# LSTM recurrence: the cell state moves from the SBUF gate tiles to PSUM, with a ScalarE copy back for the next step

A Trainium2 kernel in raw Bass, reviewed for correctness before it was run.

## The reference

~~~python
import numpy as np
import jax
import jax.numpy as jnp
def _softmax(x, axis=-1):
    return jax.nn.softmax(x, axis=axis)
def _gelu(x):
    return jax.nn.gelu(x, approximate=True)
def _silu(x):
    return jax.nn.silu(x)
def _sigmoid(x):
    return jax.nn.sigmoid(x)
def _layernorm(x, axis=-1, eps=1e-05):
    m = jnp.mean(x, axis=axis, keepdims=True)
    v = jnp.var(x, axis=axis, keepdims=True)
    return (x - m) / jnp.sqrt(v + eps)
def _scatter_add(tgt, idx, src, axis=0):
    return tgt.at[idx].add(src)
def _segment_sum(src, seg, n):
    return jax.ops.segment_sum(src, seg, n)
kernel_name = 'mk_cond_resid_d2_seqx_r4_f5b6bb'
def setup_inputs(seed: int=0):
    np.random.seed(seed)
    _w = jnp.asarray
    def _rec_inputs():
        import jax
        import jax.numpy as jnp
        _rk = jax.random.key(seed)
        x = -0.000125 + 0.9999 * jax.random.normal(jax.random.fold_in(_rk, 1), (16, 256, 256), jnp.float32)
        _lenS = 256 - jax.random.randint(jax.random.fold_in(_rk, 7), (16,), 0, max(1, 256 // 4) + 1, jnp.int32)
        _lenS2 = 256 - jax.random.randint(jax.random.fold_in(_rk, 8), (16,), 0, max(1, 256 // 4) + 1, jnp.int32)
        cond_1024 = -0.00493535 + 1.00056 * jax.random.normal(jax.random.fold_in(_rk, 11), (16, 256), jnp.float32)
        return (x, cond_1024)
    x, cond_1024 = _rec_inputs()
    def _L0_cond_setup():
        import jax, jax.numpy as jnp
        import numpy as np
        import math
        D = 256
        H = 256
        key = jax.random.key(seed)
        k1, k2, k3, k4 = jax.random.split(key, 4)
        x = jax.random.normal(k1, (64, 128, D), dtype=jnp.float32)
        h0 = jax.random.normal(k2, (64, H), dtype=jnp.float32)
        Wx = jax.random.normal(k3, (D, 4 * H), dtype=jnp.float32) / math.sqrt(D)
        Wh = jax.random.normal(k4, (H, 4 * H), dtype=jnp.float32) / math.sqrt(H)
        b = jnp.zeros((4 * H,), dtype=jnp.float32)
        return {'x': x, 'h0': h0, 'Wx': Wx, 'Wh': Wh, 'b': b}
    _L0_cond_all = _L0_cond_setup()
    _L0_cond_in = {k: v for k, v in _L0_cond_all.items() if k in ('Wx', 'Wh', 'b')}
    del _L0_cond_all
    def _L1_cond_setup():
        import jax, jax.numpy as jnp
        import numpy as np
        RANK = 8
        LN_EPS = 1e-05
        key = jax.random.key(seed)
        ks = jax.random.split(key, 8)
        B, T, D = (16, 256, 256)
        A = 256
        I = 256
        OUT = D * RANK * 4
        s = 0.02
        return {'x': jax.random.normal(ks[0], (B, T, D), jnp.float32), 'ada_emb': jax.random.normal(ks[1], (B, A), jnp.float32), 'base_up': jax.random.normal(ks[2], (D, D), jnp.float32) * s, 'base_down': jax.random.normal(ks[3], (D, D), jnp.float32) * s, 'ln_gamma': jnp.ones((A,), jnp.float32), 'ln_beta': jnp.zeros((A,), jnp.float32), 'W1': jax.random.normal(ks[4], (A, I), jnp.float32) / np.sqrt(A), 'bias1': jnp.zeros((I,), jnp.float32), 'W2': jax.random.normal(ks[5], (I, OUT), jnp.float32) / np.sqrt(I), 'bias2': jnp.zeros((OUT,), jnp.float32)}
    _L1_cond_all = _L1_cond_setup()
    _L1_cond_in = {k: v for k, v in _L1_cond_all.items() if k in ('base_up', 'base_down', 'ln_gamma', 'ln_beta', 'W1', 'bias1', 'W2', 'bias2')}
    del _L1_cond_all
    return {'x': x, 'cond_1024': cond_1024, 'L0_cond_Wx': _L0_cond_in['Wx'], 'L0_cond_Wh': _L0_cond_in['Wh'], 'L0_cond_b': _L0_cond_in['b'], 'L1_cond_base_up': _L1_cond_in['base_up'], 'L1_cond_base_down': _L1_cond_in['base_down'], 'L1_cond_ln_gamma': _L1_cond_in['ln_gamma'], 'L1_cond_ln_beta': _L1_cond_in['ln_beta'], 'L1_cond_W1': _L1_cond_in['W1'], 'L1_cond_bias1': _L1_cond_in['bias1'], 'L1_cond_W2': _L1_cond_in['W2'], 'L1_cond_bias2': _L1_cond_in['bias2']}
def reference(x, cond_1024, L0_cond_Wx, L0_cond_Wh, L0_cond_b, L1_cond_base_up, L1_cond_base_down, L1_cond_ln_gamma, L1_cond_ln_beta, L1_cond_W1, L1_cond_bias1, L1_cond_W2, L1_cond_bias2):
    import jax
    import jax.numpy as jnp
    def _L0_cond_ref(x, h0, Wx, Wh, b):
        import jax, jax.numpy as jnp
        import numpy as np
        import math
        D = 256
        H = 256
        xz = jnp.einsum('ntd,dk->ntk', x, Wx) + b
        c0 = jnp.zeros_like(h0)
        def step(carry, xz_t):
            prev_h, prev_c = carry
            z = xz_t + prev_h @ Wh
            ai, af, ao, ag = jnp.split(z, 4, axis=1)
            i = jax.nn.sigmoid(ai)
            f = jax.nn.sigmoid(af)
            o = jax.nn.sigmoid(ao)
            g = jnp.tanh(ag)
            next_c = f * prev_c + i * g
            next_h = o * jnp.tanh(next_c)
            return ((next_h, next_c), next_h)
        _, hs = jax.lax.scan(step, (h0, c0), jnp.swapaxes(xz, 0, 1))
        return jnp.swapaxes(hs, 0, 1)
    def _L1_cond_ref(x, ada_emb, base_up, base_down, ln_gamma, ln_beta, W1, bias1, W2, bias2):
        import jax, jax.numpy as jnp
        import numpy as np
        RANK = 8
        LN_EPS = 1e-05
        B, T, D = x.shape
        R = RANK
        mu = jnp.mean(ada_emb, axis=-1, keepdims=True)
        var = jnp.mean(jnp.square(ada_emb - mu), axis=-1, keepdims=True)
        c = (ada_emb - mu) / jnp.sqrt(var + LN_EPS) * ln_gamma + ln_beta
        h = jax.nn.gelu(c @ W1 + bias1, approximate=False)
        w = h @ W2 + bias2
        a1, b1, a2, b2 = [t.reshape(B, D, R) for t in jnp.split(w, 4, axis=-1)]
        u = jnp.einsum('btd,bdr->btr', x, a2)
        mid = jnp.einsum('btd,dl->btl', x, base_down) + jnp.einsum('btr,blr->btl', u, b2)
        mid = jax.nn.gelu(mid, approximate=False)
        v = jnp.einsum('blr,btl->btr', b1, mid)
        out = jnp.einsum('btl,kl->btk', mid, base_up) + jnp.einsum('bkr,btr->btk', a1, v)
        return x + out
    x = x + _L0_cond_ref(x, cond_1024, L0_cond_Wx, L0_cond_Wh, L0_cond_b)
    x = x + _L1_cond_ref(x, cond_1024, L1_cond_base_up, L1_cond_base_down, L1_cond_ln_gamma, L1_cond_ln_beta, L1_cond_W1, L1_cond_bias1, L1_cond_W2, L1_cond_bias2)
    return x
_drawn_inputs = setup_inputs
def setup_inputs(seed=0):
    import zlib
    import numpy as np
    out = dict(_drawn_inputs(seed))
    spreads = {'L0_cond_b': (0.0, 0.1),
     'L1_cond_ln_gamma': (1.0, 0.2),
     'L1_cond_ln_beta': (0.0, 0.1),
     'L1_cond_bias1': (0.0, 0.1),
     'L1_cond_bias2': (0.0, 0.1)}
    factors = {'L1_cond_base_up': 4.036, 'L1_cond_base_down': 3.93}
    for name, (base, spread) in spreads.items():
        noise = np.random.default_rng([zlib.crc32(name.encode()), seed]).standard_normal(out[name].shape)
        drawn = base * np.exp(spread * noise) if base else spread * noise
        out[name] = jnp.asarray(drawn.astype(out[name].dtype))
    for name, factor in factors.items():
        out[name] = (out[name] * factor).astype(out[name].dtype)
    return out
~~~

## The kernel before

This version passed the check below.

Parts that the change does not touch are left out, as marked.

~~~python
from contextlib import ExitStack
import concourse.bass as bass
from concourse import mybir
F32 = mybir.dt.float32
ALU = mybir.AluOpType
ACT = mybir.ActivationFunctionType
AX = mybir.AxisListType
B, T, D, H = 16, 256, 256, 256
G = 4
P = 128
NQ, NM, C = 4, 2, 32
TB = 8
NBLK = T // TB
RANK = 8
GC = 3 * C
OC = NM * C
ZW = NM * GC + OC
OG = NM
XQ = NQ
XW = G * H // XQ
LN_EPS = 1e-5
QUARTERS = (2, 1, 3, 0)
W_FIRST = 7
W_COLS = D * RANK // NQ
W_HALF = W_COLS // 2
EARLY = 2
W_PLACED = 16 * NQ
N_PIECES = 8
PIECES = ((0, 0, 0, 2, 2, 4, 5, 7, 8), (0, 1, 2, 3, 4, 5, 6, 7, 8), (0, 1, 2, 3, 4, 5, 6, 7, 8))
EVACUATE_AT = (1, 3, 5, 7)
N_X = 4
WARM_UP = 4
def lstm_adapter(nc, x, cond, Wx, Wh, b, base_up, base_down, gamma, beta, W1, bias1, W2, bias2, out):
    ctx = ExitStack()
    with ctx:
        def sb(name, shape):
            return ctx.enter_context(nc.sbuf_tensor(name, shape, F32))
        def psum(name):
            return ctx.enter_context(nc.psum_tensor(name, [P, 512], F32))
        def sem(name):
            return ctx.enter_context(nc.semaphore(name))
        ident = sb("ident", [P, P])
        zeros = sb("zeros", [P, P])
        ones = sb("ones", [P, P])
        gelu_0 = sb("gelu_0", [1, 1])
        own_row = sb("own_row", [P, B])
        neg_half = sb("neg_half", [B, 1])
        b_row = sb("b_row", [1, G * H])
        wx = sb("wx", [P, NM, G * H])
        wh = sb("wh", [P, NM, G * H])
        b_all = sb("b_all", [P, G * H])
        down = sb("down", [P, NM, D])
        up_raw = sb("up_raw", [P, NM, D])
        up_t = sb("up_t", [P, 2, D])
        a1_t = sb("a1_t", [P, D])
        b2_t = sb("b2_t", [P, D])
        b1_w = sb("b1_w", [P, 2, P])
        a2_w = sb("a2_w", [P, NM, P])
        c_in = sb("c_in", [B, D])
        c_gamma = sb("c_gamma", [B, D])
        c_beta = sb("c_beta", [B, D])
        c_mid = sb("c_mid", [B, D])
        c_sq = sb("c_sq", [B, D])
        c_norm = sb("c_norm", [B, D])
        c_stat = sb("c_stat", [B, 5])
        c_t = sb("c_t", [P, 2, B])
        w1 = sb("w1", [P, 2, D])
        b1_col = sb("b1_col", [P, 2])
        hid = sb("hid", [P, 2, B])
        w2_tiles = [sb(f"w2_{n}", [P, 2, D * RANK]) for n in range(3)]
        w2 = {q: w2_tiles[n % 3] for n, q in enumerate(QUARTERS)}
        w_bias = sb("w_bias", [P, 4, W_COLS])
        w_nat = [sb(f"w_nat{i}", [P, RANK, W_COLS // RANK]) for i in range(2)]
        w_tmp = sb("w_tmp", [P, 2, D])
        x_nat = [sb(f"x_nat{i}", [P, D]) for i in range(2)]
        x_t = [sb(f"x_t{i}", [P, NM, P]) for i in range(N_X)]
        proj = [sb(f"proj{i}", [P, G * H]) for i in range(2)]
        seed = [sb(f"seed{i}", [P, TB, ZW]) for i in range(2)]
        h_first = sb("h_first", [P, NM, B])
        gates = [[sb(f"gates{i}_{m}", [P, 4 * B]) for m in range(NM)] for i in range(2)]
        gate_o = sb("gate_o", [P, NM * B])
        prod = [sb(f"prod{m}", [P, 2 * B]) for m in range(NM)]
        h_t = [sb(f"h_t{i}", [P, NM, TB, 32]) for i in range(2)]
        xp = [sb(f"xp{i}", [P, NM, P]) for i in range(2)]
        xp_early = [sb(f"xp_early{i}", [P, NM, P]) for i in range(EARLY)]
        lanes = range(2)
        u_own = [sb(f"u_own{i}", [P, P]) for i in lanes]
        v_own = [sb(f"v_own{i}", [P, P]) for i in lanes]
        act_t = [sb(f"act_t{i}", [P, 2, P]) for i in lanes]
        y_t = sb("y_t", [P, NM, P])
        y_nat = [[sb(f"y_nat{lane}_{i}", [P, D]) for i in range(2)] for lane in lanes]
        z_bank = [psum(f"z{m}") for m in range(NM)]
        o_bank = psum("z_o")
        aux = psum("aux")
        out_bank = psum("out_bank")
        x_bank = [psum(f"x_bank{i}") for i in range(2)]
        tanc_bank = psum("tanc")
        tanc = [tanc_bank[:, 0:B], o_bank[:, 2 * OC:2 * OC + B]]
        zt = [z_bank[m][:, GC:2 * GC] for m in range(NM)]
        zt_o = o_bank[:, OC:2 * OC]
        mid_bank, up_bank = (aux, x_bank[0]), (out_bank, x_bank[1])
        consts_made = sem("consts_made")
        zeroed = sem("zeroed")
        w_loaded = {n: sem(f"{n}_loaded") for n in
                    ("wx_if", "wx_og", "wh", "b", "down", "up", "ln", "cond", "w1")}
        w2_loaded = [sem(f"w2_loaded{q}") for q in range(4)]
        w_bias_zeroed, w_bias_loaded = sem("w_bias_zeroed"), sem("w_bias_loaded")
        w_placed = [sem(f"w_placed{q}") for q in range(4)]
        wx_ready, wh_ready = sem("wx_ready"), sem("wh_ready")
        b_psum = sem("b_psum")
        b_ready = sem("b_ready")
        bits_set = sem("bits_set")
        seeds_zeroed = sem("seeds_zeroed")
        h0_psum = sem("h0_psum")
        ln_step, ln_pow = sem("ln_step"), sem("ln_pow")
        cond_t_psum, cond_t_ready = sem("cond_t_psum"), sem("cond_t_ready")
        hidden_psum, hidden_ready = sem("hidden_psum"), sem("hidden_ready")
        up_psum, up_ready = sem("up_psum"), sem("up_ready")
        w_psum, w_biased = sem("w_psum"), sem("w_biased")
        wt_psum, wt_ready = sem("wt_psum"), sem("wt_ready")
        x_loaded = [sem(f"x_loaded{i}") for i in range(2)]
        xt_psum, xt_ready = sem("xt_psum"), sem("xt_ready")
        xz_psum, xz_ready = sem("xz_psum"), sem("xz_ready")
        seed_loaded = [sem(f"seed_loaded{i}") for i in range(2)]
        both = range(NM)
        seeded = [sem(f"seeded{m}") for m in both]
        seeded_o, zo_ready = sem("seeded_o"), sem("zo_ready")
        z_ready = [sem(f"z_ready{m}") for m in both]
        gates_ready = [sem(f"gates_ready{m}") for m in both]
        prod_ready = [sem(f"prod_ready{m}") for m in both]
        cell_ready = [sem(f"cell_ready{m}") for m in both]
        tanc_ready = [sem(f"tanc_ready{m}") for m in both]
        turned = [sem(f"turned{m}") for m in both]
        turned_o = sem("turned_o")
        ht_ready = [sem(f"ht_ready{m}") for m in both]
        xp_ready = sem("xp_ready")
        u_psum, u_ready = ([sem(f"{n}{i}") for i in lanes] for n in ("u_psum", "u_ready"))
        mid_psum, act_ready = ([sem(f"{n}{i}") for i in lanes] for n in ("mid_psum", "act_ready"))
        v_psum, v_ready = ([sem(f"{n}{i}") for i in lanes] for n in ("v_psum", "v_ready"))
        out_psum, y_ready = ([sem(f"{n}{i}") for i in lanes] for n in ("out_psum", "y_ready"))
        y_psum, y_copied = ([sem(f"{n}{i}") for i in lanes] for n in ("y_psum", "y_copied"))
        stored = [[sem(f"stored{lane}_{i}") for i in range(2)] for lane in lanes]
        block = ctx.enter_context(nc.Block())
        def gate_cols(t, gate):
            quadrants = t[:, :].rearrange("p (j n) -> p j n", n=ZW)
            if gate == 2:
                return quadrants[:, :, NM * GC:ZW].rearrange("p j (m c) -> p m j c", c=C)
            place = {0: 0, 1: 1, 3: 2}[gate]
            return quadrants[:, :, 0:NM * GC].rearrange("p j (m g c) -> p g m j c", m=NM, c=C)[:, place]
        class Blk:
            def __init__(self, it, par, shift=0):
                self.k = it * 2 + par + shift
                self.par, self.turn, self.p = self.k % 2, self.k // 2, par
            def plus(self, n):
                return Blk(0, 0, self.k + n)
            def at_least(self, n):
                return self.k >= n
            def exists(self):
                return 0 <= self.k < NBLK
        def schedule(one_block):
            for pair in range(NBLK // 2):
                for par in range(2):
                    one_block(Blk(pair, par), pair < NBLK // 2 - 1)
        class Job:
            def __init__(self, blk, lane):
                self.blk, self.lane = blk, lane
                self.seq = blk.plus(-EARLY) if lane == 0 else blk
                self.xp = xp[blk.par] if lane == 0 else xp_early[blk.k]
        def follower(k):
            return Job(k.plus(-1), 0) if k.at_least(EARLY + 1) else None
        def early(k):
            n = k.k - (NBLK - 2)
            return Job(Blk(0, 0, n), 1) if 0 <= n < EARLY else None
        def deferred(k):
            return k.plus(-1).k < NBLK - 2
        end = Blk(NBLK // 2, 0)
        last = follower(end)
        @block.sync
        def _(sp):
            def load_x(f):
                first = f.k * TB
                if f.at_least(2):
                    sp.wait_ge(xt_psum, f.k - 1)
                sp.dma_start(x_nat[f.par][:, :], x[:, first:first + TB, :]).then_inc(x_loaded[f.par], 16)
            def load_seed(f):
                consumed = f.k * TB - TB
# ... lines 187 to 237 left out
                if not k.at_least(1):
                    load_w2(QUARTERS[2])
                done = follower(k.plus(-1))
                if done and done.seq.exists():
                    store_y(done)
                if early(k):
                    store_y(early(k))
            schedule(one_block)
            store_y(follower(Blk(NBLK // 2 - 1, 1)))
            store_y(last)
            for lane, jobs in enumerate((NBLK - EARLY, EARLY)):
                for i in range(2):
                    sp.wait_ge(stored[lane][i], 16 * ((jobs + 1 - i) // 2))
        @block.scalar
        def _(act):
            act.wait_ge(zeroed, 1)
            act.activation(gelu_0[:, :], zeros[0:1, 0:1], ACT.Gelu)
            def evacuate_x(f):
                act.wait_ge(xt_psum, f.k + 1)
                if f.at_least(N_X):
                    act.wait_ge(xp_ready, (f.k - N_X + 1) * 2)
                act.activation(x_t[f.k % N_X][:, :, :],
                               aux[:, 0:NM * P].rearrange("p (m t) -> p m t", m=NM), ACT.Copy,
                               scale=2.0).then_inc(xt_ready, 1)
            def seed_bank(buf, s, m):
                act.activation(z_bank[m][:, 0:GC], seed[buf][:, s, GC * m:GC * (m + 1)], ACT.Copy)\
                   .then_inc(seeded[m], 1)
            def seed_o(buf, s):
                act.activation(o_bank[:, 0:OC], seed[buf][:, s, NM * GC:ZW], ACT.Copy).then_inc(seeded_o, 1)
            def gelu_mid(a):
                act.wait_ge(mid_psum[a.lane], a.seq.k + 1)
                if a.seq.at_least(1):
                    act.wait_ge(out_psum[a.lane], a.seq.k)
                act.activation(act_t[a.lane][:, :, :],
                               mid_bank[a.lane][:, 0:2 * P].rearrange("p (l t) -> p l t", l=2),
                               ACT.Gelu, scale=0.5).then_inc(act_ready[a.lane], 1)
            def copy_y(a):
                act.wait_ge(y_psum[a.lane], a.seq.k + 1)
                if a.seq.at_least(2):
                    act.wait_ge(stored[a.lane][a.seq.par], a.seq.turn * 16)
                act.activation(y_nat[a.lane][a.seq.par][:, :], up_bank[a.lane][:, 0:D], ACT.Copy).then_inc(y_copied[a.lane], 1)
            def make_weights(k, s):
                if k == 0 and s == 3:
                    act.wait_ge(w_loaded["w1"], 32)
                    act.wait_ge(hidden_psum, 1)
                    for i in range(2):
                        act.activation(hid[:, i, :], aux[:, i * B:(i + 1) * B], ACT.Gelu,
                                       bias=b1_col[:, i:i + 1]).then_inc(hidden_ready, 1)
                if k == 0 and s in (4, 5):
                    act.wait_ge(up_psum, s - 3)
                    act.activation(up_t[:, s - 4, :], out_bank[:, 0:D], ACT.Copy).then_inc(up_ready, 1)
                if k == 2 and s in (0, 4):
                    n = s // 4
                    act.wait_ge(wt_psum, n + 1)
                    act.activation((a2_w, b1_w)[n][:, :, :], aux[:, 0:2 * P].rearrange("p (l t) -> p l t", l=2),
                                   ACT.Copy).then_inc(wt_ready, 1)
            def double_g(t, lo, ready):
                act.activation(t[:, :, lo:lo + H], t[:, :, lo:lo + H], ACT.Copy, scale=2.0).then_inc(ready, 1)
            evacuate_x(Blk(0, 0))
            act.wait_ge(w_loaded["wx_og"], 16)
            double_g(wx, 3 * H, wx_ready)
            evacuate_x(Blk(0, 1))
            act.wait_ge(w_loaded["wh"], 48)
            double_g(wh, 2 * H, wh_ready)
            act.wait_ge(bits_set, 1)
            act.wait_ge(seed_loaded[0], 16 * NQ)
            for m in both:
                seed_bank(0, 0, m)
            seed_o(0, 0)
            def one_block(k, front):
                a, e, done = follower(k), early(k), follower(k.plus(-1))
                for s in range(TB):
                    n = k.k * TB + (s + 1)
                    more = s < TB - 1 or front or k.p == 0
                    ahead, s_next = (k, s + 1) if s < TB - 1 else (k.plus(1), 0)
                    def gates_of(m):
                        act.wait_ge(turned[m], n)
                        act.activation(gates[s % 2][m][:, 0:3 * B].rearrange("p (g b) -> p g b", b=B),
                                       zt[m].rearrange("p (g c) -> p g c", c=C)[:, :, 0:B], ACT.Tanh,
                                       scale=0.25).then_inc(gates_ready[m], 1)
                    def tanh_o():
                        act.wait_ge(turned_o, n)
                        act.activation(gate_o[:, :].rearrange("p (m b) -> p m b", b=B),
                                       zt_o.rearrange("p (m c) -> p m c", c=C)[:, :, 0:B], ACT.Tanh,
                                       scale=0.25)
                    def tanh_cell(m):
                        act.wait_ge(cell_ready[m], n)
                        act.activation(tanc[m], gates[(s + 1) % 2][m][:, 3 * B:4 * B], ACT.Tanh,
                                       scale=0.5).then_inc(tanc_ready[m], 1)
                    gates_of(0)
                    if more:
                        if s == TB - 1:
                            act.wait_ge(seed_loaded[ahead.par], (ahead.turn + 1) * (16 * NQ))
                        seed_bank(ahead.par, s_next, 0)
                    gates_of(1)
                    if more:
                        seed_bank(ahead.par, s_next, 1)
                    tanh_o()
                    tanh_cell(0)
                    tanh_cell(1)
                    if more:
                        act.wait_ge(ht_ready[1], n + 1)
                        seed_o(ahead.par, s_next)
                    if s == 0 and not k.at_least(1):
                        evacuate_x(k.plus(2))
                    if not k.at_least(EARLY + 1):
                        make_weights(k.k, s)
                    if s == 2 and e:
                        gelu_mid(e)
                    if s == 3 and a:
                        gelu_mid(a)
                    if s == (4 if deferred(k) else 0) and done and done.seq.exists():
                        copy_y(done)
                    if s == 7 and e:
                        copy_y(e)
                    if s == (6 if a else 7) and k.plus(3).exists():
                        evacuate_x(k.plus(3))
            schedule(one_block)
            copy_y(follower(Blk(NBLK // 2 - 1, 1)))
            gelu_mid(last)
            copy_y(last)
        @block.tensor
        def _(pe):
            def transpose_x(f, halves):
                if 0 in halves:
                    pe.wait_ge(x_loaded[f.par], (f.turn + 1) * 16)
                for m in halves:
                    ins = pe.transpose(aux[:, m * P:(m + 1) * P], x_nat[f.par][:, m * P:(m + 1) * P], ident[:, :])
                if 1 in halves:
                    ins.then_inc(xt_psum, 1)
            def project(f, pieces):
                for i in pieces:
                    q, kc = i // 2, i % 2
                    if i == 0:
                        pe.wait_ge(xt_ready, f.k + 1)
                    if kc == 0 and not f.at_least(1):
                        if q == 0:
                            pe.wait_ge(w_loaded["wx_if"], 16)
                        if q == 1:
                            pe.wait_ge(b_ready, 3)
                        if q == 2:
                            pe.wait_ge(w_loaded["wx_og"], 16)
                        if q == 3:
                            pe.wait_ge(wx_ready, 1)
                    if kc == 0 and (f.at_least(1) or q >= 2):
                        pe.wait_ge(xz_ready, f.k * XQ + (q - 1))
                    ins = pe.matmul(x_bank[q % 2][:, 0:XW], x_t[f.k % N_X][:, kc, :], wx[:, kc, q * XW:(q + 1) * XW],
                                    start=(kc == 0), stop=(kc == 1))
                    if kc == 1:
                        ins.then_inc(xz_psum, 1)
            def down_rank(a):
                if a.lane == 0 and a.seq.at_least(1):
                    pe.wait_ge(v_ready[0], a.seq.k)
                pe.wait_ge(wt_ready, 2)
                pe.wait_ge(xp_ready, a.blk.k * 2 + 2)
                for m in both:
                    ins = pe.matmul(mid_bank[a.lane][:, 0:P], a2_w[:, m, :], a.xp[:, m, :],
                                    start=(m == 0), stop=(m == 1))
                ins.then_inc(u_psum[a.lane], 1)
            def down_full(a, parts):
                for i in parts:
                    l, part = divmod(i, 3)
                    if i == 0:
                        pe.wait_ge(w_placed[3], W_PLACED)
                        pe.wait_ge(w_loaded["down"], 16)
                        pe.wait_ge(u_ready[a.lane], a.seq.k + 1)
                    cols = slice(l * P, (l + 1) * P)
                    lhs, rhs = ((down[:, part, cols], a.xp[:, part, :]) if part < 2 else
                                (b2_t[:, cols], u_own[a.lane][:, :]))
                    ins = pe.matmul(mid_bank[a.lane][:, cols], lhs, rhs, start=(part == 0), stop=(part == 2))
                    if i == 5:
                        ins.then_inc(mid_psum[a.lane], 1)
            def up_rank(a):
                pe.wait_ge(act_ready[a.lane], a.seq.k + 1)
                for l in range(2):
                    ins = pe.matmul(mid_bank[a.lane][:, 0:P], b1_w[:, l, :], act_t[a.lane][:, l, :],
                                    start=(l == 0), stop=(l == 1))
                ins.then_inc(v_psum[a.lane], 1)
            def up_full(a, parts):
                for i in parts:
                    m, part = divmod(i, 3)
                    if i == 0:
                        if a.seq.at_least(1):
                            pe.wait_ge(y_copied[a.lane], a.seq.k)
                        pe.wait_ge(up_ready, 2)
                        pe.wait_ge(w_placed[0], W_PLACED)
                        pe.wait_ge(v_ready[a.lane], a.seq.k + 1)
                    cols = slice(m * P, (m + 1) * P)
                    lhs, rhs = ((up_t[:, part, cols], act_t[a.lane][:, part, :]) if part < 2 else
# ... lines 427 to 510 left out
            for i in range(WARM_UP):
                ins = pe.matmul((*z_bank, o_bank)[i % 3][:, 0:GC], zeros[:, :], zeros[:, 0:GC], start=True, stop=True)
            ins.then_inc(bits_set, 1)
            pe.wait_ge(consts_made, 4)
# ... lines 515 to 527 left out
            def one_block(k, front):
# ... lines 529 to 531 left out
                for s in range(TB):
# ... lines 533 to 540 left out
                    for i, (kc, m) in enumerate(order):
# ... lines 542 to 546 left out
                        for j in range(NQ):
# ... lines 548 to 551 left out
                            else:
                                unit = m * P + C * j
                                dst = z_bank[m][rows, 0:GC].rearrange("p (g c) -> p g c", c=C)
                                rhs = gates_of[:, 0:G - 1, unit:unit + C]
                            ins = pe.matmul(dst, h_prev[:, kc, :], rhs, start=False, stop=(kc == 1),
# ... lines 557 to 615 left out
                                (b2_t[:, cols], u_own[0][:, :]))
                    ins = pe.matmul(mid_bank[0][:, cols], lhs, rhs, start=(part == 0 and l == 0), stop=(part == 2),
                                    skip_group_check=True)
            ins.then_inc(mid_psum[0], 1)
            pe.wait_ge(y_copied[0], last.seq.k)
            for m in both:
                pe.matmul(up_bank[0][:, m * P:(m + 1) * P], last.xp[:, m, :], ident[:, :], start=(m == 0), stop=False,
                          skip_group_check=True)
            pe.wait_ge(act_ready[0], last.seq.k + 1)
            for l in range(2):
                ins = pe.matmul(mid_bank[1][:, 0:P], b1_w[:, l, :], act_t[0][:, l, :], start=(l == 0), stop=(l == 1))
            ins.then_inc(v_psum[0], 1)
            for l in range(2):
                pe.matmul(up_bank[0][:, 0:D], act_t[0][:, l, :], up_t[:, l, :], start=False, stop=False,
                          skip_group_check=True)
            pe.wait_ge(v_ready[0], last.seq.k + 1)
            pe.matmul(up_bank[0][:, 0:D], v_own[0][:, :], a1_t[:, :], start=False, stop=True,
                      skip_group_check=True).then_inc(y_psum[0], 1)
        @block.vector
        def _(dve):
            def evacuate_projection(f, q):
                dve.wait_ge(xz_psum, f.k * XQ + (q + 1))
                if q == 0 and f.at_least(2):
                    dve.wait_ge(seed_loaded[f.par], f.turn * (16 * NQ))
                units = "p (m j c) -> p m j c"
                dve.tensor_tensor(gate_cols(proj[f.par], q), x_bank[q % 2][:, 0:XW].rearrange(units, m=NM, c=C),
                                  b_all[:, q * XW:(q + 1) * XW].rearrange(units, m=NM, c=C), ALU.add)\
                   .then_inc(xz_ready, 1)
            def mask(bank, dst, done):
                dve.tensor_tensor(dst[:, :].rearrange("p (b t) -> p b t", b=B),
                                  bank[:, 0:P].rearrange("p (b t) -> p b t", b=B),
                                  own_row[:, :].unsqueeze(2).to_broadcast([P, B, TB]), ALU.mult).then_inc(done, 1)
            def mask_u(a, bank):
                dve.wait_ge(u_psum[a.lane], a.seq.k + 1)
                mask(bank, u_own[a.lane], u_ready[a.lane])
            def mask_v(a, bank):
                dve.wait_ge(v_psum[a.lane], a.seq.k + 1)
                mask(bank, v_own[a.lane], v_ready[a.lane])
            def add_residual(a):
                dve.wait_ge(out_psum[a.lane], a.seq.k + 1)
                dve.tensor_tensor(y_t[:, :, :], a.xp[:, :, :],
                                  up_bank[a.lane][:, 0:NM * P].rearrange("p (m t) -> p m t", m=NM), ALU.add)\
                   .then_inc(y_ready[a.lane], 1)
            dve.memset(zeros[:, :], 0.0).then_inc(zeroed, 1)
            for m in both:
                dve.memset(gates[0][m][:, 3 * B:4 * B], 0.0).then_inc(zeroed, 1)
            dve.wait_ge(b_psum, 1)
            dve.tensor_scalar(b_all[:, 0:2 * H], out_bank[:, :], 2.0, None, ALU.mult).then_inc(b_ready, 1)
            dve.wait_ge(b_psum, 2)
            dve.tensor_scalar(b_all[:, 2 * H:3 * H], x_bank[1][:, 0:H], 2.0, None, ALU.mult).then_inc(b_ready, 1)
            dve.tensor_scalar(b_all[:, 3 * H:4 * H], x_bank[1][:, H:2 * H], 4.0, None, ALU.mult).then_inc(b_ready, 1)
            dve.wait_ge(b_ready, 3)
            for q in range(XQ):
                evacuate_projection(Blk(0, 0), q)
            dve.wait_ge(h0_psum, 1)
            for m in both:
                dve.tensor_scalar(h_first[:, m, :], out_bank[:, m * B:(m + 1) * B], 2.0, None, ALU.mult)\
                   .then_inc(ht_ready[m], 1)
            dve.wait_ge(w_loaded["cond"], 16)
            dve.reduce_sum(c_stat[:, 0:1], c_in[:, :], AX.X).then_inc(ln_step, 1)
            dve.wait_ge(ln_step, 1)
            dve.tensor_scalar(c_stat[:, 1:2], c_stat[:, 0:1], -1.0 / D, None, ALU.mult).then_inc(ln_step, 1)
            dve.wait_ge(ln_step, 2)
            dve.tensor_scalar(c_mid[:, :], c_in[:, :], c_stat[:, 1:2], None, ALU.add).then_inc(ln_step, 1)
            dve.wait_ge(ln_step, 3)
            dve.tensor_tensor(c_sq[:, :], c_mid[:, :], c_mid[:, :], ALU.mult).then_inc(ln_step, 1)
            dve.wait_ge(ln_step, 4)
            dve.reduce_sum(c_stat[:, 2:3], c_sq[:, :], AX.X).then_inc(ln_step, 1)
            dve.wait_ge(ln_step, 5)
            dve.tensor_scalar(c_stat[:, 3:4], c_stat[:, 2:3], 1.0 / D, LN_EPS, ALU.mult, ALU.add).then_inc(ln_step, 1)
            for q in range(2):
                evacuate_projection(Blk(0, 1), q)
            dve.wait_ge(consts_made, 2)
            dve.reduce_sum(own_row[:, :], ident[:, :].rearrange("p (b r) -> p b r", b=B), AX.X).then_inc(zeroed, 1)
            def turn(m, n):
                dve.wait_ge(z_ready[m], n)
                dve.transpose(zt[m], z_bank[m][:, 0:GC]).then_inc(turned[m], 1)
            def turn_o(n):
                dve.wait_ge(zo_ready, n)
                dve.transpose(zt_o, o_bank[:, 0:OC]).then_inc(turned_o, 1)
            def cell_products(s, m, n):
                now = gates[s % 2][m]
                dve.wait_ge(gates_ready[m], n)
                dve.scalar_tensor_tensor(prod[m][:, :], now[:, 0:2 * B], 1.0, now[:, 2 * B:4 * B],
                                         ALU.add, ALU.mult).then_inc(prod_ready[m], 1)
            def new_cell(s, m, n):
                dve.wait_ge(prod_ready[m], n)
                dve.scalar_tensor_tensor(gates[(s + 1) % 2][m][:, 3 * B:4 * B], prod[m][:, B:2 * B], 0.5,
                                         prod[m][:, 0:B], ALU.mult, ALU.add).then_inc(cell_ready[m], 1)
            def new_hidden(k, s, m, n):
                dve.wait_ge(tanc_ready[m], n)
                dve.scalar_tensor_tensor(h_t[k.par][:, m, s, 0:B], gate_o[:, B * m:B * (m + 1)], 1.0, tanc[m],
                                         ALU.add, ALU.mult).then_inc(ht_ready[m], 1)
            def make_weights(k, s):
                if k == 0 and s == 0:
                    dve.wait_ge(ln_pow, 1)
                    dve.wait_ge(w_loaded["ln"], 32)
                    dve.scalar_tensor_tensor(c_sq[:, :], c_mid[:, :], c_stat[:, 4:5], c_gamma[:, :],
                                             ALU.mult, ALU.mult).then_inc(ln_pow, 1)
                if k == 0 and s == 1:
                    dve.wait_ge(ln_pow, 2)
                    dve.tensor_tensor(c_norm[:, :], c_sq[:, :], c_beta[:, :], ALU.add).then_inc(ln_step, 1)
                if k == 0 and s == 2:
                    dve.wait_ge(cond_t_psum, 1)
                    dve.tensor_copy(c_t[:, :, :], aux[:, 0:2 * B].rearrange("p (k b) -> p k b", k=2))\
                       .then_inc(cond_t_ready, 1)
                if k > 0 and s % 2 == 0:
                    u = ((k - 1) * TB + s) // 2
                    n, h = divmod(u, 2)
                    dve.wait_ge(w_psum, u + 1)
                    if u == 0:
                        dve.wait_ge(w_bias_loaded, 16 * NQ)
                    if h == 0 and n >= 2:
                        dve.wait_ge(w_placed[QUARTERS[n - 2]], W_PLACED)
                    pairs = "p (d r) -> p d r"
                    dst = w_nat[n % 2][:, :, W_HALF // RANK * h:W_HALF // RANK * (h + 1)]
                    dve.tensor_tensor(dst.rearrange("p r d -> p d r"),
                                      out_bank[:, 0:W_HALF].rearrange(pairs, r=RANK),
                                      w_bias[:, QUARTERS[n], W_HALF * h:W_HALF * (h + 1)].rearrange(pairs, r=RANK),
                                      ALU.add).then_inc(w_biased, 1)
            def h_free(k):
                dve.wait_ge(xp_ready, k.k * 2 - 2)
            def one_block(k, front):
                a, e, f, done = follower(k), early(k), k.plus(2), follower(k.plus(-1))
                for s in range(TB):
                    n = k.k * TB + (s + 1)
                    turn(0, n)
                    turn(1, n)
                    cell_products(s, 0, n)
                    turn_o(n)
                    new_cell(s, 0, n)
                    cell_products(s, 1, n)
                    new_cell(s, 1, n)
                    new_hidden(k, s, 0, n)
                    new_hidden(k, s, 1, n)
                    if s == 0 and a:
                        mask_u(a, mid_bank[a.lane])
                    if s == 0 and e:
                        mask_u(e, mid_bank[e.lane])
                    if s == 3 and e:
                        mask_v(e, mid_bank[e.lane])
                    if s == 4 and a:
                        if not front:
                            h_free(k.plus(1))
                        mask_v(a, mid_bank[a.lane])
                    if s == 2 and deferred(k) and done and done.seq.exists():
                        add_residual(done)
                    if not k.at_least(1) and s < 2:
                        evacuate_projection(Blk(0, 1), 2 + s)
                    if front and k.at_least(1) and s in EVACUATE_AT:
                        if s == EVACUATE_AT[-1]:
                            h_free(k.plus(1))
                        evacuate_projection(f, EVACUATE_AT.index(s))
                    if not k.at_least(1) and s in (2, 5, 6, 7):
                        evacuate_projection(f, max(0, s - 4))
                    if not k.at_least(EARLY + 1):
                        make_weights(k.k, s)
            schedule(one_block)
            mask_u(last, mid_bank[1])
            mask_v(last, mid_bank[1])
        @block.gpsimd
        def _(pool):
            pool.memset(ident[:, :], 0.0).then_inc(consts_made, 1)
            pool.wait_ge(consts_made, 1)
            pool.affine_select(out=ident[:, :], in_=ident[:, :], compare_op=ALU.not_equal, fill=1.0, base=0,
                               pattern=[[-1, P]], channel_multiplier=1).then_inc(consts_made, 1)
            pool.memset(neg_half[:, :], -0.5).then_inc(consts_made, 1)
            pool.memset(ones[:, :], 1.0).then_inc(consts_made, 1)
            def add_h(k):
                pool.wait_ge(xt_ready, k.k + 1)
                dst = xp[k.par] if k.at_least(EARLY) else xp_early[k.k]
                if k.at_least(EARLY + 2):
                    pool.wait_ge(y_psum[0], k.k - EARLY - 1)
                for m in both:
                    pool.wait_ge(ht_ready[m], k.k * TB + (TB + 1))
# ... lines 791 to 819 left out
_INS = ["x", "cond_1024", "L0_cond_Wx", "L0_cond_Wh", "L0_cond_b", "L1_cond_base_up", "L1_cond_base_down",
        "L1_cond_ln_gamma", "L1_cond_ln_beta", "L1_cond_W1", "L1_cond_bias1", "L1_cond_W2", "L1_cond_bias2"]
def kernel(**inputs):
# ... lines 823 to 828 left out
    for name in _INS:
        a = _np.ascontiguousarray(inputs[name])
        arrays[f"in_{name}"] = a
        args.append(nc.dram_tensor(f"in_{name}", a.shape, _mybir.dt.from_np(a.dtype), kind="ExternalInput").ap())
    args.append(nc.dram_tensor("out_0", (B, T, D), F32, kind="ExternalOutput").ap())
# ... lines 834 to 837 left out
~~~

## The change

The new cell state is on the critical path of every recurrent step: VectorE writes it and ScalarE takes its tanh. This version has VectorE write both halves into spare columns of a PSUM bank, where ScalarE reads with less latency than from SBUF. Once both tanhs are issued, one ScalarE copy, `keep_cells`, puts both halves into the next step's gate tiles, which are merged into one tile per parity so that a single instruction covers them. The arithmetic is unchanged.

~~~diff
--- before.py
+++ after.py
@@ -76,9 +76,10 @@
         x_t = [sb(f"x_t{i}", [P, NM, P]) for i in range(N_X)]
         proj = [sb(f"proj{i}", [P, G * H]) for i in range(2)]
         seed = [sb(f"seed{i}", [P, TB, ZW]) for i in range(2)]
         h_first = sb("h_first", [P, NM, B])
-        gates = [[sb(f"gates{i}_{m}", [P, 4 * B]) for m in range(NM)] for i in range(2)]
+        gates_of_both = [sb(f"gates{i}", [P, NM * 4 * B]) for i in range(2)]
+        gates = [[g[:, 4 * B * m:4 * B * (m + 1)] for m in range(NM)] for g in gates_of_both]
         gate_o = sb("gate_o", [P, NM * B])
         prod = [sb(f"prod{m}", [P, 2 * B]) for m in range(NM)]
         h_t = [sb(f"h_t{i}", [P, NM, TB, 32]) for i in range(2)]
         xp = [sb(f"xp{i}", [P, NM, P]) for i in range(2)]
@@ -95,8 +96,10 @@
         out_bank = psum("out_bank")
         x_bank = [psum(f"x_bank{i}") for i in range(2)]
         tanc_bank = psum("tanc")
         tanc = [tanc_bank[:, 0:B], o_bank[:, 2 * OC:2 * OC + B]]
+        both_cells = z_bank[1][:, 2 * GC:2 * GC + NM * B]
+        cell = [both_cells[:, B * m:B * (m + 1)] for m in range(NM)]
         zt = [z_bank[m][:, GC:2 * GC] for m in range(NM)]
         zt_o = o_bank[:, OC:2 * OC]
         mid_bank, up_bank = (aux, x_bank[0]), (out_bank, x_bank[1])
         consts_made = sem("consts_made")
@@ -321,10 +324,12 @@
                                        zt_o.rearrange("p (m c) -> p m c", c=C)[:, :, 0:B], ACT.Tanh,
                                        scale=0.25)
                     def tanh_cell(m):
                         act.wait_ge(cell_ready[m], n)
-                        act.activation(tanc[m], gates[(s + 1) % 2][m][:, 3 * B:4 * B], ACT.Tanh,
-                                       scale=0.5).then_inc(tanc_ready[m], 1)
+                        act.activation(tanc[m], cell[m], ACT.Tanh, scale=0.5).then_inc(tanc_ready[m], 1)
+                    def keep_cells():
+                        act.activation(gates_of_both[(s + 1) % 2][:, :].rearrange("p (m g b) -> p m g b", m=NM, b=B)
+                                       [:, :, 3, :], both_cells.rearrange("p (m b) -> p m b", b=B), ACT.Copy)
                     gates_of(0)
                     if more:
                         if s == TB - 1:
                             act.wait_ge(seed_loaded[ahead.par], (ahead.turn + 1) * (16 * NQ))
@@ -335,8 +340,9 @@
                     tanh_o()
                     tanh_cell(0)
                     tanh_cell(1)
                     if more:
+                        keep_cells()
                         act.wait_ge(ht_ready[1], n + 1)
                         seed_o(ahead.par, s_next)
                     if s == 0 and not k.at_least(1):
                         evacuate_x(k.plus(2))
@@ -699,9 +705,9 @@
                 dve.scalar_tensor_tensor(prod[m][:, :], now[:, 0:2 * B], 1.0, now[:, 2 * B:4 * B],
                                          ALU.add, ALU.mult).then_inc(prod_ready[m], 1)
             def new_cell(s, m, n):
                 dve.wait_ge(prod_ready[m], n)
-                dve.scalar_tensor_tensor(gates[(s + 1) % 2][m][:, 3 * B:4 * B], prod[m][:, B:2 * B], 0.5,
+                dve.scalar_tensor_tensor(cell[m], prod[m][:, B:2 * B], 0.5,
                                          prod[m][:, 0:B], ALU.mult, ALU.add).then_inc(cell_ready[m], 1)
             def new_hidden(k, s, m, n):
                 dve.wait_ge(tanc_ready[m], n)
                 dve.scalar_tensor_tensor(h_t[k.par][:, m, s, 0:B], gate_o[:, B * m:B * (m + 1)], 1.0, tanc[m],
~~~

## The check

The check is the build for the chip, then a run in the instruction-level simulator with its race detector on. The run must end, and the outputs must be finite and agree with the reference within bounds. The ways it can end:

A. it passes
B. a data race: two accesses to the same memory (SBUF, PSUM or DRAM) that nothing orders, a PSUM bank conflict among them
C. a semaphore race: a wait that different increments can meet, or an increment or clear that is not ordered with a wait and can change what the wait sees
D. deadlock or hang: instructions wait on each other for ever, whether the build finds the cycle, the simulator stops, or the run times out
E. NaN or inf turns up in an output or on the way
F. wrong values: finite, but they differ from the reference by more than the check allows
G. a read of memory that was never written or still holds another tile's data, or an access out of bounds
H. the build refuses the kernel: no space, an operand or instruction that the hardware rules do not allow, or a check of the builder such as low-precision accumulation
I. the chip stops the program with an error

## The review, before the run

**Layout and shapes.** With `GC` = 96 and `B` = 16, `z_bank[1]` holds gate sums in columns 0:96, `zt[1]` in 96:192 and `both_cells` in 192:224 of 512. No bytes overlap. `gates_of_both[i]` has 128 columns, and its "p (m g b)" view at g = 3 is [P, 2, 16], matching the source. The old slices of `gates[i][m]` still work on the new views. Safe.

**Gate tiles.** `keep_cells` carries no increment. `cell_products` of the next step waits for `gates_ready[m]`, which a later ScalarE instruction raises. The passing version already relies on this pattern for `gate_o`. The overwritten columns were last read by the products of step s-1, long before `cell_ready` reaches n. Only the very last step has `more` false, and nothing reads its copy. Step 0 reads the memset zeros, and parity carries over because `TB` is 8. Safe.

**Bytes of `cell[m]`.** `new_cell` of the next step follows `gates_ready[m]` at n+1, hence follows `keep_cells` in ScalarE order. Both tanhs wait for `cell_ready[m]` at n. Safe byte for byte.

**Semaphore counts.** No increment is added or removed, and `cell_ready[m]` and `tanc_ready[m]` still rise once per step. No new wait exists, so no new deadlock.

**Operand rules, numerics, uninitialised reads.** `new_cell` reads two SBUF tensors and writes fp32 to PSUM. The ScalarE reads follow the writes. Written-bits do not matter here: these columns are never a matmul output, and `zt[1]` already lives in the same bank under the same conditions. The values are those of the old version.

**PSUM banks: the doubtful place.** The Trainium skill's PSUM page says that two engines may not touch one bank and quadrant at the same time, even at disjoint columns. All these accesses span 128 partitions, so quadrants give no separation.

In the shown recurrence, the old code hands each bank over by semaphore. `tanc[0]` and `tanc[1]` sit in different banks. `seed_o` waits for `ht_ready[1]` although its columns are disjoint from `tanc[1]`, which makes sense as bank protection. Before the change `z_bank[1]` had a clean chain: PE, `turn(1)`, `gates_of(1)`, `seed_bank(..., 1)`, PE. The cells add accesses outside that chain:

1. VectorE's `new_cell(s, 0, n)` writes `z_bank[1]` after `prod_ready[0]`, which depends on `gates_ready[0]` only. ScalarE meanwhile proceeds to `seed_bank(ahead.par, s_next, 0)`, `gates_of(1)` (reads `z_bank[1]`) and `seed_bank(ahead.par, s_next, 1)` (writes it). VectorE first waits for `gates_ready[1]` in `cell_products(s, 1, n)`, which comes after `new_cell(s, 0, n)`. Nothing orders the pair.

2. `new_cell(s, 1, n)` writes the bank after `gates_ready[1]`. `tanh_cell(0)` reads `cell[0]` from the same bank after `cell_ready[0]`. No wait connects them, and both fall in the same short part of the step.

3. `keep_cells` reads the bank after the increment of `tanc_ready[1]`. That increment releases `new_hidden(k, s, 1, n)`, then `ht_ready[1]`, then PE's next matmuls into `z_bank[1]`. `seeded[1]` was already raised by `seed_bank` before the tanhs, so PE has no wait that covers `keep_cells`.

The first pair exists from the first step, n = 1, and recurs in all 256. It holds whether the detector judges by ordering or by overlap in time: after `gates_ready[0]`, VectorE has only a product and `turn_o` before `new_cell`, while ScalarE has one seed copy before it enters `z_bank[1]`.

The place deserving least trust is `both_cells = z_bank[1][:, 2 * GC:2 * GC + NM * B]`. A pass would require the detector to compare bytes only.

A 0.09, B 0.86, C 0.01, D 0.01, E 0.005, F 0.01, G 0.005, H 0.005, I 0.005

Forecast: B

## The result

The version failed with a data race.

~~~text
PsumBankConflict: PSUM bank conflict (core 0): DVE WRITE(z1) and the earlier Activation WRITE(z1) both use PSUM bank 1, partitions 0-31, and nothing orders them: the earlier instruction is Activation instruction #12 and engine DVE is only synchronized with Activation instructions through #9. Two engines may not access one 2048-byte PSUM bank within the same 32-partition quadrant at the same time, reads included and whether or not their bytes overlap (here partitions 0-127 on Activation and 0-127 on DVE): the bank is one single-ported RAM per partition and the hardware does not arbitrate. On trn2 the NEFF runs to completion and NRT reports TRAINIUM_NC_ERROR_TYPE_PSUM_COLLISION (NRT_EXEC_COMPLETED_WITH_ERR, code 1004), a colliding read can return corrupted data and a colliding Activation or DVE write is mostly dropped; measured for every pairing of a PE write, an Activation read or write and a DVE read or write in one block, clean across quadrants and across banks. Order the two with a semaphore wait, or put them on different banks. (neuron-cc's scheduler fences such pairs, in a pass concourse does not run; Tile serializes the accesses to each PSUM bank.)
Prior Instruction I-474 : ACT Activation out=[dt.float32@z1_set:[[512, 128], [1, 96]]] in=[dt.float32@seed0_set+352:[[2048, 128], [1, 96]], 0, 1, 0] func=ActivationFunctionType.Copy  update:S[seeded1]++1
Current Instruction I-13712 : DVE TensorScalarPtr wait:S[prod_ready0]>=1 out=[dt.float32@z1_set+192:[[512, 128], [1, 16]]] in=[dt.float32@prod0_set+16:[[32, 128], [1, 16]], 0.5, dt.float32@prod0_set:[[32, 128], [1, 16]]] op0=AluOpType.mult reverse0=False op1=AluOpType.add reverse1=False apply_transpose=False is_tensor_scalar_addr=False is_scalar_tensor_tensor=True is_tensor_tensor_scan=False negate_second_output=False  update:S[cell_ready0]++1
~~~

## The repair

A later version passed the same check. Against the failing version:

~~~diff
--- before.py
+++ after.py
@@ -71,40 +71,40 @@
         w2 = {q: w2_tiles[n % 3] for n, q in enumerate(QUARTERS)}
         w_bias = sb("w_bias", [P, 4, W_COLS])
         w_nat = [sb(f"w_nat{i}", [P, RANK, W_COLS // RANK]) for i in range(2)]
         w_tmp = sb("w_tmp", [P, 2, D])
         x_nat = [sb(f"x_nat{i}", [P, D]) for i in range(2)]
         x_t = [sb(f"x_t{i}", [P, NM, P]) for i in range(N_X)]
         proj = [sb(f"proj{i}", [P, G * H]) for i in range(2)]
         seed = [sb(f"seed{i}", [P, TB, ZW]) for i in range(2)]
         h_first = sb("h_first", [P, NM, B])
-        gates_of_both = [sb(f"gates{i}", [P, NM * 4 * B]) for i in range(2)]
-        gates = [[g[:, 4 * B * m:4 * B * (m + 1)] for m in range(NM)] for g in gates_of_both]
+        gates_both = [sb(f"gates{i}", [P, NM, 4 * B]) for i in range(2)]
+        gates = [[g[:, m, :] for m in range(NM)] for g in gates_both]
         gate_o = sb("gate_o", [P, NM * B])
-        prod = [sb(f"prod{m}", [P, 2 * B]) for m in range(NM)]
+        prod_both = sb("prod", [P, NM, 2 * B])
+        prod = [prod_both[:, m, :] for m in range(NM)]
         h_t = [sb(f"h_t{i}", [P, NM, TB, 32]) for i in range(2)]
         xp = [sb(f"xp{i}", [P, NM, P]) for i in range(2)]
         xp_early = [sb(f"xp_early{i}", [P, NM, P]) for i in range(EARLY)]
         lanes = range(2)
         u_own = [sb(f"u_own{i}", [P, P]) for i in lanes]
         v_own = [sb(f"v_own{i}", [P, P]) for i in lanes]
         act_t = [sb(f"act_t{i}", [P, 2, P]) for i in lanes]
         y_t = sb("y_t", [P, NM, P])
         y_nat = [[sb(f"y_nat{lane}_{i}", [P, D]) for i in range(2)] for lane in lanes]
         z_bank = [psum(f"z{m}") for m in range(NM)]
         o_bank = psum("z_o")
         aux = psum("aux")
         out_bank = psum("out_bank")
         x_bank = [psum(f"x_bank{i}") for i in range(2)]
         tanc_bank = psum("tanc")
         tanc = [tanc_bank[:, 0:B], o_bank[:, 2 * OC:2 * OC + B]]
-        both_cells = z_bank[1][:, 2 * GC:2 * GC + NM * B]
-        cell = [both_cells[:, B * m:B * (m + 1)] for m in range(NM)]
+        cell = [tanc_bank[:, B:2 * B], z_bank[1][:, 2 * GC:2 * GC + B]]
         zt = [z_bank[m][:, GC:2 * GC] for m in range(NM)]
         zt_o = o_bank[:, OC:2 * OC]
         mid_bank, up_bank = (aux, x_bank[0]), (out_bank, x_bank[1])
         consts_made = sem("consts_made")
         zeroed = sem("zeroed")
         w_loaded = {n: sem(f"{n}_loaded") for n in
                     ("wx_if", "wx_og", "wh", "b", "down", "up", "ln", "cond", "w1")}
         w2_loaded = [sem(f"w2_loaded{q}") for q in range(4)]
         w_bias_zeroed, w_bias_loaded = sem("w_bias_zeroed"), sem("w_bias_loaded")
@@ -320,34 +320,29 @@
                                        scale=0.25).then_inc(gates_ready[m], 1)
                     def tanh_o():
                         act.wait_ge(turned_o, n)
                         act.activation(gate_o[:, :].rearrange("p (m b) -> p m b", b=B),
                                        zt_o.rearrange("p (m c) -> p m c", c=C)[:, :, 0:B], ACT.Tanh,
                                        scale=0.25)
                     def tanh_cell(m):
                         act.wait_ge(cell_ready[m], n)
                         act.activation(tanc[m], cell[m], ACT.Tanh, scale=0.5).then_inc(tanc_ready[m], 1)
-                    def keep_cells():
-                        act.activation(gates_of_both[(s + 1) % 2][:, :].rearrange("p (m g b) -> p m g b", m=NM, b=B)
-                                       [:, :, 3, :], both_cells.rearrange("p (m b) -> p m b", b=B), ACT.Copy)
                     gates_of(0)
                     if more:
                         if s == TB - 1:
                             act.wait_ge(seed_loaded[ahead.par], (ahead.turn + 1) * (16 * NQ))
                         seed_bank(ahead.par, s_next, 0)
                     gates_of(1)
-                    if more:
-                        seed_bank(ahead.par, s_next, 1)
                     tanh_o()
                     tanh_cell(0)
                     tanh_cell(1)
                     if more:
-                        keep_cells()
+                        seed_bank(ahead.par, s_next, 1)
                         act.wait_ge(ht_ready[1], n + 1)
                         seed_o(ahead.par, s_next)
                     if s == 0 and not k.at_least(1):
                         evacuate_x(k.plus(2))
                     if not k.at_least(EARLY + 1):
                         make_weights(k.k, s)
                     if s == 2 and e:
                         gelu_mid(e)
                     if s == 3 and a:
@@ -702,18 +697,21 @@
             def cell_products(s, m, n):
                 now = gates[s % 2][m]
                 dve.wait_ge(gates_ready[m], n)
                 dve.scalar_tensor_tensor(prod[m][:, :], now[:, 0:2 * B], 1.0, now[:, 2 * B:4 * B],
                                          ALU.add, ALU.mult).then_inc(prod_ready[m], 1)
             def new_cell(s, m, n):
                 dve.wait_ge(prod_ready[m], n)
                 dve.scalar_tensor_tensor(cell[m], prod[m][:, B:2 * B], 0.5,
                                          prod[m][:, 0:B], ALU.mult, ALU.add).then_inc(cell_ready[m], 1)
+            def keep_cells(s):
+                dve.scalar_tensor_tensor(gates_both[(s + 1) % 2][:, :, 3 * B:4 * B], prod_both[:, :, B:2 * B], 0.5,
+                                         prod_both[:, :, 0:B], ALU.mult, ALU.add)
             def new_hidden(k, s, m, n):
                 dve.wait_ge(tanc_ready[m], n)
                 dve.scalar_tensor_tensor(h_t[k.par][:, m, s, 0:B], gate_o[:, B * m:B * (m + 1)], 1.0, tanc[m],
                                          ALU.add, ALU.mult).then_inc(ht_ready[m], 1)
             def make_weights(k, s):
                 if k == 0 and s == 0:
                     dve.wait_ge(ln_pow, 1)
                     dve.wait_ge(w_loaded["ln"], 32)
                     dve.scalar_tensor_tensor(c_sq[:, :], c_mid[:, :], c_stat[:, 4:5], c_gamma[:, :],
@@ -747,18 +745,19 @@
                     n = k.k * TB + (s + 1)
                     turn(0, n)
                     turn(1, n)
                     cell_products(s, 0, n)
                     turn_o(n)
                     new_cell(s, 0, n)
                     cell_products(s, 1, n)
                     new_cell(s, 1, n)
                     new_hidden(k, s, 0, n)
+                    keep_cells(s)
                     new_hidden(k, s, 1, n)
                     if s == 0 and a:
                         mask_u(a, mid_bank[a.lane])
                     if s == 0 and e:
                         mask_u(e, mid_bank[e.lane])
                     if s == 3 and e:
                         mask_v(e, mid_bank[e.lane])
                     if s == 4 and a:
                         if not front:
~~~

## Which parts matter

Each of these was run through the same check:

- only the part of the repair at lines 338 to 339 (from `if more:`) of the failing version: failed with a data race ("PsumBankConflict: PSUM bank conflict (core 0): DVE WRITE(z1) and the earlier Activation READ(z1) both use PSUM bank 1, partitions 0-31, and nothing orders them: the earlier instruction is Activation instruction #11 and engine DVE is only synchronized with Activation instructions through #9. Two engines may not access one 2048-byte PSUM bank within the same 32-partition quadrant at the same time, reads included and whether or not their bytes overlap (here partitions 0-127 on Activation and 0-127 on DVE): the bank is one single-ported RAM per partition and")
- only the part of the repair at lines 344 to 344 (from `keep_cells()`) of the failing version: read memory that it had not written, or went out of bounds ("RuntimeError: Attempt to read data for sbuf tensor gates1 (id: 53) accessed memory that's partially uninitialized")
- the repair without its part at lines 100 to 101 (from `both_cells = z_bank[1][:, 2 * GC:2 * GC + NM * B]`) of the failing version: failed with a data race ("PsumBankConflict: PSUM bank conflict (core 0): DVE WRITE(z1) and the earlier Activation READ(z1) both use PSUM bank 1, partitions 0-31, and nothing orders them: the earlier instruction is Activation instruction #11 and engine DVE is only synchronized with Activation instructions through #9. Two engines may not access one 2048-byte PSUM bank within the same 32-partition quadrant at the same time, reads included and whether or not their bytes overlap (here partitions 0-127 on Activation and 0-127 on DVE): the bank is one single-ported RAM per partition and")
- the repair without its part at lines 338 to 339 (from `if more:`) of the failing version: failed with a data race, as before
- the repair without its part at lines 711 to 756 (from `def new_hidden(k, s, m, n):`) of the failing version: read memory that it had not written, or went out of bounds ("RuntimeError: Attempt to read data for sbuf tensor gates1 (id: 53) accessed memory that's partially uninitialized")

## Why

**The fault.** The change puts both cells in one PSUM bank with the line `both_cells = z_bank[1][:, 2 * GC:2 * GC + NM * B]`. Cell 0 then lies in columns 192:208 of the bank where half 1 keeps its gate sums. VectorE writes cell 0 at a time when ScalarE may still be using that bank for half 1.

**The two instructions.** The write goes to `z1_set+192`, waits for `prod_ready0` >= 1 and raises `cell_ready0`. That is `new_cell(s, 0, n)` at n = 1. The ScalarE write reads `seed0_set+352`. With `ZW` = 256 and `GC` = 96, 352 = 256 + 96, so it is `seed_bank(ahead.par, s_next, 1)` with `s_next` = 1, issued in step s = 0.

**The count.** ScalarE's instructions run, from 1:
- `gelu_0`, 1
- `evacuate_x`, `double_g`, `evacuate_x`, `double_g`, 2 to 5
- the first two seeds and `seed_o`, 6 to 8
- `gates_of(0)`, 9
- the next seed of bank 0, 10
- `gates_of(1)`, 11
- the next seed of bank 1, 12

VectorE's latest ScalarE wait before `new_cell(s, 0, n)` is `dve.wait_ge(gates_ready[m], n)` with m = 0, raised by instruction 9. It waits for `gates_ready[1]` only afterwards, in `cell_products(s, 1, n)`. So both 11 (a read) and 12 (a write) are unordered with the cell write. Columns do not matter, because the bank is the unit.

**What the repair does.**
- `cell = [tanc_bank[:, B:2 * B], z_bank[1][:, 2 * GC:2 * GC + B]]` moves cell 0 to the bank of `tanc[0]`. ScalarE enters that bank only in `tanh_cell(0)`, after `cell_ready[0]`. VectorE next enters it after `tanc_ready[0]`.
- `seed_bank(ahead.par, s_next, 1)` moves behind `tanh_cell(1)`. `new_cell(s, 1, n)` was already ordered after `gates_of(1)`, and now the seed follows `cell_ready[1]`.
- `keep_cells` moves to VectorE and recomputes the cells from `prod_both`, all in SBUF. It no longer touches PSUM.

These lines order or separate the accesses, so they cure the fault.

**What the runs decide.** Removing only the early seed moved the report to instruction 11, `gates_of(1)`. The full repair without the new `cell` line failed on that same read. So within this repair cell 0 must leave the bank. The repair without the removal of the early seed failed with a data race "as before". That run issued the seed of bank 1 twice per step, early and late, so it does not isolate the early seed, and its pair is not printed. By the code the early seed is unordered with `new_cell(s, 1, n)`, so within this repair, which keeps cell 1 in `z_bank[1]`, it has to move or be ordered by a wait.

Two runs, one applying only the replacement of `keep_cells()` and one leaving the VectorE copy out, stopped on uninitialised `gates1`. They show that something must write the next step's cell columns. They say nothing for or against a bank conflict.

Renaming `gates_of_both` and giving it three dimensions leaves the same bytes and has nothing to do with the race. Merging `prod` serves only the single VectorE copy. Neither was run alone.

**Not settled.** `tanh_cell(0)` against `new_cell(s, 1, n)` is also unordered in the failing version by the code, but no run isolates it. Whether the ScalarE `keep_cells` also raced with PE depends on waits in lines left out.

## On a chip

It could do harm on a chip: the Trainium skill's PSUM page says that any two of these engines on one bank and quadrant at once raise `PSUM_COLLISION` (status 1004), that a colliding ScalarE or VectorE write is mostly dropped, and that disjoint columns do not help. A lost write here would be a seed or a cell value. Whether the two accesses overlap in time on a given run is not shown; nothing in the code prevents it.

## The review in hindsight

The review was right, and named the reported pair. The deciding step was to ask which ScalarE semaphore VectorE holds when it writes cell 0: "depends on `gates_ready[0]` only", while ScalarE goes on to `gates_of(1)` and the seed of bank 1. The tool names that seed, and two of the partial runs then name that read.

One flaw is real. Item 3 says "PE has no wait that covers `keep_cells`". The PE loop's waits are in lines left out, and a wait on `seeded_o`, raised after `keep_cells`, placed before the matmuls into `z_bank[1]` would cover it. That item should have been marked as open. It did not affect the forecast.

## What to carry to other kernels

When a value moves from SBUF into spare columns of a PSUM bank, list every engine's accesses to the whole bank over one step, since disjoint columns give no protection. For each new access, find which of the other engine's instructions its engine's waits so far cover, directly or through other engines; anything issued later on the bank is unordered unless it waits in turn for the new access. One remedy may not be enough: here the repair failed without the new place for cell 0, and failed again with the early seed left in beside the late one.
